# A change to a kernel

A Trainium2 kernel in Tile. Each change is traced through the code before it is run; then its result is given, and at the end why.

## The reference

~~~python
import numpy as np
import jax
import jax.numpy as jnp
def _softmax(x, axis=-1):
    return jax.nn.softmax(x, axis=axis)
def _gelu(x):
    return jax.nn.gelu(x, approximate=True)
def _silu(x):
    return jax.nn.silu(x)
def _sigmoid(x):
    return jax.nn.sigmoid(x)
def _layernorm(x, axis=-1, eps=1e-5):
    m = jnp.mean(x, axis=axis, keepdims=True)
    v = jnp.var(x, axis=axis, keepdims=True)
    return (x - m) / jnp.sqrt(v + eps)
def _scatter_add(tgt, idx, src, axis=0):
    return tgt.at[idx].add(src)
def _segment_sum(src, seg, n):
    return jax.ops.segment_sum(src, seg, n)
kernel_name = 'mk_adj_preln_d1_adj_1024_bb4573'
def setup_inputs(seed: int = 0):
    np.random.seed(seed)
    _w = jnp.asarray
    def _rec_inputs():
        import jax
        import jax.numpy as jnp
        _gk = jax.random.key(seed)
        x = -0.0002928 + 1 * jax.random.normal(jax.random.fold_in(_gk, 1), (2708, 1024), jnp.float32)
        _a = jax.random.bernoulli(jax.random.fold_in(_gk, 2), 0.0014771, (2708, 2708))
        _af = _a.astype(jnp.float32)
        adj = _af
        return x, adj
    x, adj = _rec_inputs()
    def _L0_gnn_setup():
        import jax, jax.numpy as jnp
        import numpy as np
        import math
        SENT_DIM = 1024
        N_SENT = 4096
        key = jax.random.key(seed)
        ks = jax.random.split(key, 8)
        D = SENT_DIM
        s = 1.0 / math.sqrt(D)
        return {'sent_embed': jax.random.normal(ks[0], (N_SENT, D), dtype=jnp.float32), 'adj_tensor': jax.random.randint(ks[1], (N_SENT, N_SENT), 0, 2).astype(jnp.float32), 'W_q': jax.random.uniform(ks[2], (D, D), jnp.float32, -s, s), 'b_q': jax.random.uniform(ks[3], (D,), jnp.float32, -s, s), 'W_k': jax.random.uniform(ks[4], (D, D), jnp.float32, -s, s), 'b_k': jax.random.uniform(ks[5], (D,), jnp.float32, -s, s), 'W_v': jax.random.uniform(ks[6], (D, D), jnp.float32, -s, s), 'b_v': jax.random.uniform(ks[7], (D,), jnp.float32, -s, s)}
    _L0_gnn_all = _L0_gnn_setup()
    _L0_gnn_in = {k: v for k, v in _L0_gnn_all.items() if k in ('W_q', 'b_q', 'W_k', 'b_k', 'W_v', 'b_v', )}
    del _L0_gnn_all
    return {
        "x": x,
        "adj": adj,
        "L0_gnn_W_q": _L0_gnn_in["W_q"],
        "L0_gnn_b_q": _L0_gnn_in["b_q"],
        "L0_gnn_W_k": _L0_gnn_in["W_k"],
        "L0_gnn_b_k": _L0_gnn_in["b_k"],
        "L0_gnn_W_v": _L0_gnn_in["W_v"],
        "L0_gnn_b_v": _L0_gnn_in["b_v"],
    }
def reference(x, adj, L0_gnn_W_q, L0_gnn_b_q, L0_gnn_W_k, L0_gnn_b_k, L0_gnn_W_v, L0_gnn_b_v):
    import jax
    import jax.numpy as jnp
    def _L0_gnn_ref(sent_embed, adj_tensor, W_q, b_q, W_k, b_k, W_v, b_v):
        import jax, jax.numpy as jnp
        import numpy as np
        import math
        SENT_DIM = 1024
        N_SENT = 4096
        q = sent_embed @ W_q.T + b_q
        k = sent_embed @ W_k.T + b_k
        v = sent_embed @ W_v.T + b_v
        scale = 1.0 / math.sqrt(sent_embed.shape[-1])
        z = scale * (q @ k.T)
        spare_z = z * adj_tensor
        spare_z = jnp.where(spare_z == 0.0, jnp.asarray(-10000.0, spare_z.dtype), spare_z)
        attn = jax.nn.softmax(spare_z, axis=1)
        out = attn @ v
        return jax.nn.relu(out)
    h = jnp.maximum(_layernorm(x, axis=-1), 0.0)
    x = x + _L0_gnn_ref(h, adj, L0_gnn_W_q, L0_gnn_b_q, L0_gnn_W_k, L0_gnn_b_k, L0_gnn_W_v, L0_gnn_b_v)
    return x
~~~

## The kernel

This version passes the check below. Parts that the changes do not touch are left out, as marked.

~~~python
import math
from contextlib import ExitStack, nullcontext
import concourse.bass as bass
import concourse.tile as tile
from concourse import mybir
from concourse.masks import make_identity
from concourse._compat import with_exitstack
from concourse.expressions import smin
FT = mybir.dt.float32
U32 = mybir.dt.uint32
I32 = mybir.dt.int32
U16 = mybir.dt.uint16
AF = mybir.ActivationFunctionType
ALU = mybir.AluOpType
AX = mybir.AxisListType
P = 128
NB = 512
WQ = 1
EPS = 1e-5
MASKED = -10000.0
SLOTS = 16
PARTS = 4
RATE = 0.0014771
# ... lines 24 to 35 stand in the diff
    pmf = [math.comb(nodes, k) * RATE**k * (1 - RATE) ** (nodes - k) for k in range(SLOTS + 1)]
    counts = []
    for t in range(count):
        k = 1
        while k < SLOTS:
            above = max(0.0, 1.0 - sum(pmf[: k + 1]))
            if n * above < 0.01 if t == 0 else n * above + 4 * math.sqrt(n * above * (1 - above)) <= t * P:
                break
            k += 1
        counts.append(k)
    return counts
@with_exitstack
def tile_preln_masked_attention(
    ctx: ExitStack,
# ... lines 50 to 52 left out
    wq: bass.AP,
    bq: bass.AP,
    wk: bass.AP,
# ... lines 56 to 59 left out
):
    nc = tc.nc
    N, D = x.shape
    DC = D // P
    NH = D // NB
    scale = 1.0 / math.sqrt(D)
    tiles = [(t, min(P, N - t)) for t in range(0, N, P)]
    NT = len(tiles)
    FULL = N // P
    REST = N - FULL * P
    assert REST
    K = slot_counts(EARLY * P, EARLY) + slot_counts(N - EARLY * P, FULL - EARLY) + [0]
    PW = N // PARTS
    assert PW * PARTS == N
    wq_rows = wq.rearrange("o p c w -> o (p c w)")
    wk_rows = wk.rearrange("o p c w -> o (p c w)")
    const = ctx.enter_context(tc.tile_pool(name="const", bufs=1, side="left"))
    dram = ctx.enter_context(tc.tile_pool(name="dram", bufs=1, space=bass.MemoryType.DRAM))
    psum = ctx.enter_context(tc.tile_pool(name="psum", bufs=4, space=bass.MemoryType.PSUM))
    h_dram = dram.tile([N, D], FT, name="h_dram")
    q_dram = dram.tile([EARLY * P, D], FT, name="q_dram")
    q_late = dram.tile([(FULL - EARLY) * P, D], FT, name="q_late")
# ... lines 82 to 85 left out
    parts = [(0, EARLY), (EARLY, NT)]
# ... lines 87 to 94 left out
    before = const.tile([P, P], FT, name="before")
    nc.gpsimd.affine_select(before, ones, pattern=[[1, P]], compare_op=ALU.is_ge, fill=0.0,
                            base=-1, channel_multiplier=-1)
    bq_sb = const.tile([P, DC], FT, name="bq_sb")
    bk_sb = const.tile([P, DC], FT, name="bk_sb")
# ... lines 100 to 113 left out
    past = const.tile([P, NT], FT, name="past")
    zall = const.tile([P, NT, SLOTS], FT, name="zall")
    nc.vector.memset(zall, 1.0)
    some_edge = const.tile([P, NT], FT, name="some_edge")
    nc.vector.memset(some_edge, 1.0)
    for t in EMPTY + (NT - 1,):
        nc.vector.memset(some_edge[:, t:t + 1], 0.0)
    large = const.tile([P, 2], FT, name="large")
    pos_i = const.tile([P, NT], U32, name="pos_i")
    rows_i = const.tile([P, NT], I32, name="rows_i")
    nc.gpsimd.iota(rows_i, pattern=[[P, NT]], base=0, channel_multiplier=1)
# ... lines 125 to 127 left out
    nc.vector.tensor_scalar(past, past, float(N) - 0.5, float(SLOTS + 1), op0=ALU.is_gt, op1=ALU.mult)
    ND = SLOTS + 2
    down_i = const.tile([P, ND], I32, name="down_i")
    nc.gpsimd.iota(down_i, pattern=[[-1, ND]], base=SLOTS, channel_multiplier=0)
    down = const.tile([P, ND], FT, name="down")
    nc.vector.tensor_copy(down, down_i)
    t = 0
    while t < NT:
        e = t
        while e < NT and K[e] == K[t]:
            e += 1
        nc.vector.memset(cap[:, t:e], float(K[t]))
        t = e
    nc.gpsimd.affine_select(cap[:, NT - 2:NT - 1], cap[:, NT - 2:NT - 1], pattern=[[0, 1]], compare_op=ALU.is_ge,
# ... lines 142 to 146 left out
    first = const.tile([P, PARTS, 8], FT, name="first")
    nc.vector.tensor_copy(first, first_i)
    ph = ExitStack()
    core = ph.enter_context(tc.tile_pool(name="core", bufs=1, side="right"))
    M = core.tile([P, 2, 2, 4, NB], FT, name="M")
    work = ph.enter_context(tc.tile_pool(name="work", bufs=3, side="right"))
    stat = ph.enter_context(tc.tile_pool(name="stat", bufs=4, side="right"))
    search = ExitStack()
    edge = search.enter_context(tc.tile_pool(name="edge", bufs=1, side="right"))
    adj_sb = []
    for i in range(3):
        adj_sb.append(edge.tile([P, PARTS, PW + 8], FT, name=f"adj{i}"))
        nc.vector.memset(adj_sb[i][:, :, PW:], 1.0)
    def row_tile(name):
        return work.tile([P, D], FT, tag="row", name=name, bufs=ROWS)
    def stats(group):
        G = len(group)
        mv = stat.tile([P, 4, 2], FT, tag="mv", name="mv")
        if tiles[group[-1]][1] < P:
            nc.vector.memset(mv, 1.0)
        xs = []
        for i, t in enumerate(group):
            t0, n = tiles[t]
            if EARLY + 4 <= t < EARLY + 7:
                xt = work.tile([P, D], FT, tag="q", name=f"x_{t}", bufs=4)
            else:
                xt = row_tile(f"x_{t}")
# ... lines 174 to 188 stand in the diff
        nc.vector.reciprocal(r[:, 1, :G], r[:, 0, :G])
        nc.vector.scalar_tensor_tensor(r[:, 2, :G], var, EPS, r[:, 1, :G], op0=ALU.add, op1=ALU.mult)
# ... lines 191 to 204 stand in the diff
            nc.gpsimd.dma_start(h_dram[t0:t0 + n, :], xt[:n])
            nc.gpsimd.tensor_add(hsum[:n], hsum[:n], xt[:n])
    normed, adj_loads, roots, last_of, kept = {}, [], [], {}, {}
# ... lines 208 to 214 stand in the diff
                with tc.issue_after(roots[-1].ins) if roots else nullcontext():
                    if step[0] == "s":
                        lo, hi = step[1:].split("-")
                        stats(range(int(lo), int(hi) + 1))
                    else:
                        adj_loads.append(edges(int(step[1:])))
    seen = []
    def edges(t):
        t0, n = tiles[t]
        a = adj_sb[t % 3]
        load = nc.sync.dma_start(a[:n, :, :PW], adj[t0:t0 + n, :].rearrange("p (g w) -> p g w", g=PARTS))
        sized = edge.tile([P, PARTS, PW], mybir.dt.uint8, tag="sized", name="sized")
        nc.scalar.activation(sized[:n], a[:n, :, :PW], AF.Abs, accum_out=total[:n, t:t + 1])
        first_t, last_t = next(b for b in BATCHES if b[0] <= t <= b[1])
        G = last_t - first_t + 1
        if t == first_t:
            seen.append(stat.tile([P, 4, PARTS, 8], U32, tag="at", name="at", bufs=2))
# ... lines 232 to 234 left out
        if t == last_t:
            cand = stat.tile([P, 4, PARTS * 8], FT, tag="cand", name="cand", bufs=2)
            flat_at = at[:n, 0:G].rearrange("p t g k -> p t (g k)")
            base = first[:n].rearrange("p g k -> p (g k)").unsqueeze(1).to_broadcast([n, G, PARTS * 8])
            nc.vector.tensor_tensor(cand[:n, 0:G], base, flat_at, op=ALU.subtract)
            nc.vector.scalar_tensor_tensor(cand[:n, 0:G], flat_at, float(PW) - 0.5, cand[:n, 0:G],
                                           op0=ALU.is_lt, op1=ALU.mult)
            for i in range(G):
# ... lines 243 to 246 left out
    def half_turned(xt, s):
        pt = psum.tile([P, 4, P], FT, tag="tp", name="pt")
        for c in range(4):
            k = s * 4 + c
            nc.tensor.transpose(pt[:, c, :], xt[:, k * P:(k + 1) * P], ident)
        return pt
    def turned(xt, name):
        hT = work.tile([P, D], FT, tag="hT", name=f"T_{name}", bufs=2).rearrange("p (c q) -> p c q", q=P)
        for s in range(DC // 4):
            nc.scalar.copy(hT[:, s * 4:(s + 1) * 4, :], half_turned(xt, s))
        return hT
    def seeded(row):
        banks = []
        for h in range(NH):
            banks.append(psum.tile([P, NB], FT, tag="acc", name=f"ps{h}"))
            nc.scalar.copy(banks[h], row[:, h * NB:(h + 1) * NB])
        return banks
    def query(hT, banks, name, first=False, between=(), mid=None):
        q = work.tile([P, D], FT, tag="q", name=f"q_{name}", bufs=4)
        order = [(h, c) for h in range(NH) for c in range(DC)]
        if first:
            order.sort(key=lambda hc: hc[1] >= DC // 2)
        def evict(h):
            nc.scalar.copy(q[:, h * NB:(h + 1) * NB], banks[h])
        for h, c in order:
            if mid is not None and (h, c) == (1, 5):
                evict(0)
                mid(mm)
                follow(between[0])
            mm = nc.tensor.matmul(banks[h], hT[:, c, :], M[:, c // 4, h, c % 4, :], start=False,
                                  stop=(c == DC - 1), skip_group_check=True)
        for h in range(NH) if mid is None else (1,):
            evict(h)
        follow(between[1])
# ... lines 281 to 317 stand in the diff
                wq_sb[o].rearrange("o (p c) -> o p c", c=DC)[:, :, :H]
        def a_tile(o, high, i):
            return wq_sb[o].rearrange("o (p c) -> o c p", c=DC)[:, H * high + i, :]
        def b_half(o, high):
            return wk_sb[o][:, NB:] if high else wk_sb[o][:, :NB]
        def t1_of(o):
# ... lines 324 to 331 stand in the diff
            return dst[:, :, :, half * pw:(half + 1) * pw]
        def taken(bank):
            return bank.rearrange("q (p j c) -> q j c p", j=2, c=4)
        def evicted(bank, g, half, i):
            nc.scalar.activation(place(g, half, i), taken(bank), AF.Copy, scale=scale)
        def joined(bank, g, half, i):
# ... lines 338 to 343 stand in the diff
        for i in range(H):
            cleared = nc.tensor.matmul(Y[i], zeros[:, :P], zeros[:, :NB], start=True, stop=True)
        with tc.issue_after(cleared.ins):
# ... lines 347 to 394 stand in the diff
            pw = P // NH
# ... lines 396 to 402 stand in the diff
            evicted(Y[i], 1, 0, i)
            if i == 1:
# ... lines 405 to 424 stand in the diff
            return nc.gpsimd.indirect_dma_start(out=dst, out_offset=None, in_=src, in_offset=off,
                                                bounds_check=N - 1, oob_is_err=False)
        return nc.gpsimd.indirect_dma_start(out=dst, out_offset=None, in_=src, in_offset=off)
    rows_of = {}
    FIRST = (EARLY - SINGLE) // 2
    def first_rows(n):
        rows_of[FIRST + n] = [row_tile(f"qr_{t}") for t in (EARLY + 2 * n, EARLY + 2 * n + 1)]
        for k, row in enumerate(rows_of[FIRST + n]):
            last = gather(row, h_dram[:, :], EARLY + 2 * n + k, SLOTS, P)
        return last
    def tiles_of(lo, hi):
        return list(enumerate(tiles))[lo:hi]
    def put(lo, hi):
        puts = []
        for t, (t0, n) in tiles_of(lo, hi):
# ... lines 440 to 442 left out
            for other in puts:
                tc.declare_no_dep(put.ins, other.ins, reason="rows of a permutation")
            puts.append(put)
        full = min(hi, FULL)
        loads = [nc.gpsimd.dma_start(ptab[:, lo:full, :],
                                     tab_dram[lo * P:full * P, :].rearrange("(t p) w -> p t w", p=P))]
        if hi > FULL:
            loads.append(nc.gpsimd.dma_start(ptab[:REST, FULL, :], tab_dram[FULL * P:, :]))
        for load in loads:
            for put in puts:
                tc.add_manual_dep(load.ins, put.ins.name,
                                  mybir.DependencyInfo(mybir.DependencyClass.Sync, mybir.DependencyReason.DATA),
                                  reason="every row of the part")
        return loads[-1]
    def sort():
        s1 = row_tile("sort")
        s2 = work.tile([P, D], FT, tag="hT", name="hot", bufs=2)
        found = s1[:, 0:NT * SLOTS].rearrange("p (t s) -> p t s", s=SLOTS)
        nc.vector.tensor_scalar(found, keys, 0.0, None, op0=ALU.is_gt)
        nc.vector.tensor_reduce(deg, found, AX.X, ALU.add)
# ... lines 463 to 466 left out
        W = ND * NT
        hot = s2[:, 0:W]
        for lo, hi in parts:
            n = hi - lo
            nc.vector.tensor_tensor(hot[:, ND * lo:ND * hi].rearrange("p (d t) -> p d t", d=ND),
                                    deg[:, lo:hi].unsqueeze(1).to_broadcast([P, ND, n]),
                                    down.unsqueeze(2).to_broadcast([P, ND, n]), op=ALU.is_equal)
        ps_in = psum.tile([P, NB], FT, tag="tp", name="ps_in")
        nc.tensor.matmul(ps_in[:, :W], before, hot, start=True, stop=True)
        ps_all = psum.tile([P, NB], FT, tag="tp", name="ps_all")
        nc.tensor.matmul(ps_all[:, :W], ones, hot, start=True, stop=True)
        nc.vector.tensor_scalar(tab.bitcast(U32)[:, :, 0:SLOTS], keys, -1.0, float(N), op0=ALU.mult, op1=ALU.add)
# ... lines 479 to 481 left out
        nc.vector.tensor_tensor_scan(run, cnt, cnt, 0.0, op0=ALU.add, op1=ALU.max)
# ... lines 483 to 485 left out
        for lo, hi in parts:
            nc.vector.tensor_reduce(deg[:, lo:hi], run[:, ND * lo:ND * hi].rearrange("p (d t) -> p t d", d=ND),
                                    AX.X, ALU.add)
        placed = nc.vector.tensor_copy(pos_i, deg)
        put(EARLY, NT)
        with tc.issue_after(first_rows(0).ins):
            loaded = put(0, EARLY)
        with tc.issue_after(loaded.ins):
# ... lines 494 to 496 left out
    def blocks(xa, xb, eng=None):
        ops = {}
        def held(name, bank):
            ops[name] = small(name).rearrange("p (c q) -> p c q", q=P)
            nc.scalar.copy(ops[name], bank)
        def put(name, a, b, op, eng=None):
            ops[name] = small(name).rearrange("p (c q) -> p c q", q=P)
            step = (eng or nc.vector).tensor_tensor(ops[name], a, b, op=op)
            if eng is None:
                behind.append(step)
        def upper():
            held("a11", half_turned(xa, 0))
            held("a12", half_turned(xa, 1))
        def lower():
            held("a22", half_turned(xb, 1))
            a21 = half_turned(xb, 0)
            put("s1", ops["a22"], a21, ALU.add)
            put("s3", ops["a11"], a21, ALU.subtract)
            put("s2", ops["s1"], ops["a11"], ALU.subtract, eng)
            put("s4", ops["a12"], ops["s2"], ALU.subtract, eng)
        return ops, upper, lower
    placed = []
    def banks_for(row):
        return_ = []
        for h in range(NH):
            return_.append(psum.tile([P, NB], FT, tag="acc", name=f"ps{h}"))
            nc.scalar.copy(return_[h], row[:, h * NB:(h + 1) * NB])
# ... lines 524 to 530 stand in the diff
    ops_of[0][1]()
    natural_rows(1)
    banks_of = {}
# ... lines 534 to 540 stand in the diff
    nc.scalar.copy(part, ps[:, 0:3])
    nc.vector.tensor_copy(bb_sb, part[:, 0:1])
    nc.vector.tensor_mul(large, part[:, 0:2], part[:, 0:3:2])
# ... lines 544 to 552 stand in the diff
        att = ph.enter_context(tc.tile_pool(name="att", bufs=1, side="right", reuse_waits="tile"))
        for i in range(HIGH):
            slots.append(att.tile([P, D], FT, name=f"g{i}"))
        for c in range(4):
            for k, (i, j) in enumerate(((0, 0), (0, 1), (1, 1), (1, 0))):
# ... lines 558 to 564 stand in the diff
            for c in range(4):
                b11, b12 = slots[2 * c][:, :NB], slots[2 * c][:, NB:]
                b22, b21 = slots[2 * c + 1][:, :NB], slots[2 * c + 1][:, NB:]
                nc.vector.tensor_sub(b11, b12, b11)
                nc.vector.tensor_sub(b12, b22, b12)
                nc.vector.tensor_sub(b22, b22, b11)
                nc.vector.tensor_sub(b21, b21, b22)
                for k, r in enumerate((b11, b22, b12, b21)):
                    nc.sync.dma_start(tv_dram[k][:, c, :], r)
    wanted, g_of, tq, first_q = [], {}, {}, []
    outs = []
    def scatter(y, t, n):
        to = nc.gpsimd.indirect_dma_start(
            out=out, out_offset=bass.IndirectOffsetOnAxis(ap=ptab.bitcast(U32)[:n, t, SLOTS:SLOTS + 1], axis=0),
            in_=y[:n], in_offset=None)
        for other in outs:
            tc.declare_no_dep(to.ins, other.ins, reason="rows of a permutation")
        outs.append(to)
# ... lines 583 to 585 left out
    def fetch(t):
        assert t in formed
        if t not in g_of:
            ask(t)
        tq[t] = work.tile([P, D], FT, tag="hT", name=f"pq_{t}", bufs=2)
        if t < EARLY:
            got = gather(tq[t], q_dram[:, :], t, SLOTS, P)
            if t == order[0]:
                first_q.append(got)
        else:
            nc.gpsimd.dma_start(tq[t], q_late[(t - EARLY) * P:(t - EARLY + 1) * P, :])
    def fill():
        while wanted and free:
            t, s = wanted.pop(0)
            g = free.pop(0)
            with tc.issue_after(first_q[0].ins) if first_q else nullcontext():
                gather(g, h_dram[:, :], t, s, P, skip=True)
            g_of[t].append(g)
    def chained(step):
        with tc.issue_after(chain[-1].ins):
            chain.append(step())
    def scores(t, then):
        k = K[t]
        at[t] = list(range(k))
        for s in range(k):
            fill()
            junk = work.tile([P, D], mybir.dt.uint8, tag="junk", name="junk2", bufs=1)
            chained(lambda: nc.vector.scalar_tensor_tensor(
                junk, g_of[t][s], 1.0, tq[t], op0=ALU.mult, op1=ALU.mult, accum_out=zall[:, t, s:s + 1]))
            if s < k - WIDE:
                free.append(g_of[t][s])
            yield 1.3
        tq.pop(t)
# ... lines 619 to 629 left out
    def weights(t):
# ... lines 631 to 636 left out
        if t in EMPTY:
            assert summed
            nc.vector.memset(w[:, 0:1], MASKED)
            nc.vector.tensor_scalar(coef[:, :k], ok, -1.0, -MASKED, op0=ALU.add, op1=ALU.mult)
            nc.vector.tensor_mul(w[:, 1:1 + k], z, ok)
            nc.vector.tensor_add(w[:, 1:1 + k], w[:, 1:1 + k], coef[:, :k])
            nc.vector.tensor_reduce(m[:, 0:1], w[:, 0:1 + k], AX.X, ALU.max, negate=True)
            nc.scalar.activation(w[:, 0:1 + k], w[:, 0:1 + k], AF.Exp, bias=m[:, 0:1], accum_out=m[:, 1:2])
            nc.vector.scalar_tensor_tensor(m[:, 2:3], w[:, 0:1], float(N - 1 - k), m[:, 1:2], op0=ALU.mult, op1=ALU.add)
            nc.vector.reciprocal(m[:, 3:4], m[:, 2:3])
            nc.vector.tensor_scalar(coef[:, :k], w[:, 1:1 + k], w[:, 0:1], m[:, 3:4], op0=ALU.subtract, op1=ALU.mult)
            nc.vector.tensor_mul(m[:, 2:3], w[:, 0:1], m[:, 3:4])
            nc.scalar.activation(u, hsum, AF.Copy, scale=m[:, 2:3])
        else:
            with tc.issue_after(chain[-1].ins):
                nc.vector.scalar_tensor_tensor(w[:, :k], w[:, :k], 1.0, ok, op0=ALU.mult, op1=ALU.mult, accum_out=m[:, 1:2])
                nc.vector.reciprocal(m[:, 3:4], m[:, 1:2])
                chain.append(nc.vector.tensor_scalar(coef[:, :k], w[:, :k], m[:, 3:4], None, op0=ALU.mult))
            nc.scalar.activation(u, g_of[t][0], AF.Copy, scale=coef[:, at[t][0]:at[t][0] + 1])
            free.append(g_of[t][0])
        us[t] = u, coef
    def sums(t):
        u, coef = us.pop(t)
        for s in range(0 if t in EMPTY else 1, K[t]):
            fill()
            chained(lambda: nc.vector.scalar_tensor_tensor(
                u, g_of[t][s], coef[:, at[t][s]:at[t][s] + 1], u, op0=ALU.mult, op1=ALU.add))
            free.append(g_of[t][s])
            yield 1.3
        fill()
        g_of.pop(t)
# ... lines 668 to 671 left out
        done.add(t)
    def attention(order):
        for t in order[:2]:
            ask(t)
        with tc.issue_after(chain[-1].ins):
            for lo, hi in parts:
                nc.vector.tensor_scalar(valid[:, lo:hi], ptab.bitcast(U32)[:, lo:hi, 0:SLOTS], float(N) - 0.5, NONE,
# ... lines 679 to 681 left out
        fetch(order[0])
        after = order[1:] + [None, None]
        yield from scores(order[0], after[0])
        for i, t in enumerate(order):
            nxt = after[i]
            ahead = nxt is not None and K[t] + K[nxt] <= HIGH + 1
            part = scores(nxt, after[i + 1]) if nxt is not None else iter(())
            if ahead:
                for _ in range(2):
                    yield next(part, 0.0)
            weights(t)
            yield 0.6
            if ahead:
                yield from part
            yield from sums(t)
# ... lines 697 to 703 stand in the diff
    spent, now = [0.0], [0]
    def near(t):
        return any(t in unit[1:] for unit in units[:now[0] + 3] if unit[0] == "o")
    def advance(us):
        spent[0] -= us
        while spent[0] < 0:
            step = next(stream, None)
            if step is None:
                break
            spent[0] += step
    def add_block(bank, a, b, last=True):
        for c in range(4):
            mm = nc.tensor.matmul(bank, a[:, c, :], b[:, c, :], start=False, stop=(c == 3), skip_group_check=True)
        return mm
    opened_of = {}
    def opened(n):
        if n not in banks_of:
            return
        X, Z = banks_of[n]
        ops = ops_of[n][0]
        add_block(X, ops["a11"], M[:, 0, 0])
        Y = psum.tile([P, NB], FT, tag="acc", name="psy")
        nc.scalar.copy(Y, X)
        products.append(add_block(Z, ops["s1"], T[:, 0]))
        p5 = small("p5")
        nc.scalar.copy(p5, Z)
        opened_of[n] = Y, p5
    def multiply(n, results, after):
        X, Z = banks_of.pop(n)
        ops = ops_of.pop(n)[0]
        Y, p5 = opened_of.pop(n)
        after(0)
        after(1)
        products.append(add_block(Y, ops["s2"], T[:, 1]))
        u2 = small("u2")
        nc.scalar.copy(u2, Y)
        after(2)
        add_block(X, ops["a12"], M[:, 1, 0])
        results[0](X)
        after(3)
        add_block(Z, ops["s4"], M[:, 1, 1])
        results[2](Z, u2)
        after(4)
        products.append(add_block(Y, ops["s3"], T[:, 2]))
        results[1](Y, p5)
        after(5)
        if n != FIRST - 1:
            opened(n + 1)
        add_block(Y, ops["a22"], T[:, 3])
        results[3](Y)
        if n == FIRST - 1:
            opened(n + 1)
        after(6)
    lo, hi = slice(0, NB), slice(NB, D)
    def q_results(ta, tb):
        qa = work.tile([P, D], FT, tag="q", name=f"q_{ta}", bufs=4)
        qb = work.tile([P, D], FT, tag="q", name=f"q_{tb}", bufs=4)
        def store(q, t):
            dst = q_dram[t * P:(t + 1) * P, :] if t < EARLY else q_late[(t - EARLY) * P:(t - EARLY + 1) * P, :]
# ... lines 763 to 781 left out
    def o_results(ta, tb):
# ... lines 783 to 789 left out
        def c12(Z, u2):
            nc.vector.tensor_add(u2, Z, u2)
            nc.scalar.activation(ya[:, hi], u2, AF.Relu)
            if ta == NT - 2:
                nc.sync.dma_start(tail_dram, ya[P - 1:, :])
            send(add_x(ya, ta))
            sent.append((ya, ta))
        def c21(Y):
            nc.scalar.activation(yb[:, lo], Y, AF.Relu)
            send(add_x(yb, tb))
            sent.append((yb, tb))
        return c11, c22, c12, c21
    sent = []
    def send(behind):
        while sent:
            y, t = sent.pop(0)
            with tc.issue_after(behind.ins):
                scatter(y, t, P)
    def tail(t):
        n = tiles[t][1]
        y = work.tile([P, D], FT, tag="q", name=f"y_{t}", bufs=4)
# ... lines 811 to 816 left out
    o_pairs = [(order[i], order[i + 1]) for i in range(0, FULL - 1, 2)]
    alone = order[-1]
    units = [("q",) + p for p in q_pairs] + [("o",) + p for p in o_pairs]
    def load_rows(unit):
        kind, *pair = unit
        rows = []
        for t in pair:
            if t in held:
                rows.append(held.pop(t))
                continue
            rows.append(row_tile(f"{kind}r_{t}"))
            if kind == "q":
                gather(rows[-1], h_dram[:, :], t, SLOTS, P)
            else:
                assert t in done, (t, done)
# ... lines 832 to 836 left out
    def all_rows():
        for h in range(NH):
            ps_h = psum.tile([P, NB], FT, tag="tp", name="ps_h")
            nc.tensor.matmul(ps_h, ones, hsum[:, h * NB:(h + 1) * NB], start=True, stop=True)
            nc.scalar.copy(hsum[:, h * NB:(h + 1) * NB], ps_h)
        summed.append(True)
    opened(0)
    for n, unit in enumerate(units):
        kind, ta, tb = unit
        now[0] = n
        if n == FIRST:
            ordered.enter_context(tc.manual_schedule(engines={mybir.EngineType.DVE}))
        if FIRST - 1 <= n <= FIRST + 2:
            i, j = ((0, 0), (0, 1), (1, 0), (1, 1))[n - FIRST + 1]
            nc.sync.dma_start(m_dram[i, j], M[:, i, j])
        share = (20.0 if kind == "q" else 19.0) / 7
# ... lines 853 to 859 stand in the diff
                ts_of_wv()
            if n == FIRST - 1 and i == 5:
                chain.append(behind[-1])
                next(stream)
            if n == FIRST - 1 and i == 6:
                chain.append(behind[-1])
            if (n, i) >= (FIRST, 0):
                advance(share)
            if nxt is not None:
                if i == (3 if n == FIRST - 1 else 0):
                    ops_of[n + 1] = blocks(*rows_of[n + 1], nc.gpsimd if n + 1 < FIRST - 1 else None)
                    ops_of[n + 1][1]()
                if i == (4 if n == FIRST - 1 else 2):
                    ops_of[n + 1][2]()
                    rows_of.pop(n + 1)
                    if n == last_q - 1:
                        all_rows()
                if i == 3:
                    banks_of[n + 1] = banks_for(bp_sb)
                if i == 2 and n + 2 < FIRST:
                    natural_rows(n + 2)
                if i == (2 if n == FIRST else 4) and n + 2 >= FIRST and n + 2 < len(units) and n + 2 not in rows_of:
# ... lines 882 to 884 left out
            if (n, i) in steps_at:
                follow(steps_at[n, i])
# ... lines 887 to 891 left out
            for k, at in enumerate(((0, 0), (0, 1), (0, 3), (0, 4), (0, 5), (0, 6), (1, 2))):
                if (n - last_q, i) == at:
                    place, src = ((M[:, 0, 0], of_wv(0, 0)), (T[:, 0], tv_dram[0]), (T[:, 1], tv_dram[1]),
                                  (M[:, 1, 0], of_wv(1, 0)), (M[:, 1, 1], of_wv(1, 1)), (T[:, 2], tv_dram[2]),
                                  (T[:, 3], tv_dram[3]))[k]
# ... lines 897 to 901 left out
    zs = work.tile([P, D], FT, tag="hT", name="zs", bufs=2)
    z1, z2 = zs[:, 0:NT * SLOTS], zs[:, NT * SLOTS:2 * NT * SLOTS]
    flat = zall.rearrange("p t s -> p (t s)")
    with tc.issue_after(chain[-1].ins):
        nc.vector.scalar_tensor_tensor(z1, flat, 0.0, valid.rearrange("p t s -> p (t s)"), op0=ALU.is_equal, op1=ALU.mult)
        nc.vector.tensor_mul(z2, flat, flat)
        nc.vector.scalar_tensor_tensor(z1, z2, FAR * FAR, z1, op0=ALU.is_gt, op1=ALU.add)
        nc.vector.tensor_reduce(many, z1, AX.X, ALU.add)
        nc.vector.scalar_tensor_tensor(some_edge, ptab[:, :, SLOTS + 1], 0.0, some_edge, op0=ALU.is_equal, op1=ALU.mult)
# ... lines 911 to 914 left out
        nc.vector.tensor_reduce(deg[:, 0:1], cap, AX.X, ALU.add)
        nc.vector.tensor_add(many, many, deg[:, 0:1])
    ps_f = psum.tile([P, NB], FT, tag="tp", name="ps_f")
    nc.tensor.matmul(ps_f[:, 0:1], ones, many, start=True, stop=True)
    nc.vector.tensor_copy(flag, ps_f[:, 0:1])
    half_i = stat.tile([P, NH], U32, tag="half_i", name="half_i", bufs=1)
    for h in range(NH):
        nc.vector.tensor_scalar(half_i[:, h:h + 1], ptab.bitcast(U32)[:, alone, SLOTS:SLOTS + 1], float(NH), float(h),
                                op0=ALU.mult, op1=ALU.add)
    def scatter_half(h, cols):
        to = nc.gpsimd.indirect_dma_start(
            out=out.rearrange("n (h w) -> (n h) w", h=NH),
            out_offset=bass.IndirectOffsetOnAxis(ap=half_i[:, h:h + 1], axis=0), in_=y[:, cols], in_offset=None)
        for other in outs:
            tc.declare_no_dep(to.ins, other.ins, reason="rows of a permutation")
# ... lines 930 to 935 left out
    X, Z = banks_for(bp_sb)
# ... lines 937 to 950 left out
    with tc.If(some > 0):
        with tc.tile_pool(name="big", bufs=1, side="right") as big, tc.tile_pool(
            name="gen", bufs=1, side="right"
        ) as gen:
            hT = big.tile([P, DC, N], FT, name="hT_all")
# ... lines 956 to 980 left out
                    pt = psum.tile([P, 4, P], FT, tag="tp", name="g_pt")
# ... lines 982 to 985 left out
            with tc.For_i(0, NT) as i:
                r0 = nc.snap(smin(i * P, N - P))
# ... lines 988 to 992 left out
                    pt = psum.tile([P, 4, P], FT, tag="tp", name="g_ph")
# ... lines 994 to 996 left out
                junk = gen.tile([P, D], FT, tag="junk", name="g_junk")
                nc.vector.scalar_tensor_tensor(junk, ht, 1.0, c_sb, op0=ALU.mult, op1=ALU.mult,
                                               accum_out=q[:, D:D + 1])
# ... lines 1000 to 1018 left out
                    pt = psum.tile([P, 4, P], FT, tag="tp", name="g_pq")
# ... lines 1020 to 1036 left out
                    pt = psum.tile([P, 4, P], FT, tag="tp", name="g_pp")
# ... lines 1038 to 1050 left out
                    pt = psum.tile([P, 4, P], FT, tag="tp", name="g_pu")
                    nc.tensor.transpose(pt[:, 0, :], u[:, k * P:(k + 1) * P], ident)
                    nc.vector.tensor_copy(qT[:, k, :], pt[:, 0, :])
                y = gen.tile([P, D], FT, tag="junk", name="g_y")
# ... lines 1055 to 1081 left out
def kernel(**inputs):
# ... lines 1083 to 1089 left out
    for name, a in _layouts(inputs).items():
        a = _np.ascontiguousarray(a)
        arrays[f"in_{name}_dram"] = a
        args.append(nc.dram_tensor(f"in_{name}_dram", a.shape, _mybir.dt.from_np(a.dtype), kind="ExternalInput").ap())
# ... lines 1094 to 1098 left out
~~~

## The check

Each version is built for the chip and then run in the instruction-level simulator with its race detector on. The run must end, and the outputs must be finite and agree with the reference within bounds. A version can fail by a data race, a semaphore race, a deadlock, NaN or inf, wrong values, a read of memory that it has not written, or a refusal by the build. The simulator fills memory that was never written with NaN and refuses most reads of bytes that still belong to an earlier tile. Tile gives a tile its slot at its first write; tiles of one tag take their slots in the order in which the code first writes them, while other ready work may be reordered; a deadlock over slots is found when the kernel is built.

## Change 1, to the kernel above

~~~diff
--- before.py
+++ after.py
@@ -24,12 +24,14 @@
 TW = 18
 ROWS = 7
 HIGH = 11
-EMPTY = (12, 20)
-EARLY = 13
+EMPTY = (10, 20)
+EARLY = 11
 SINGLE = 1
 NONE = 1e-30
 FAR = 20.0
 WIDE = 8
+LIGHT = 3
+ROOT = 32
 BATCHES = ((0, 3), (4, 7), (8, 11), (12, 15), (16, 19), (20, 20), (21, 21))
 def slot_counts(n, count):
     nodes = 2708
@@ -174,15 +176,24 @@
             if t < EARLY:
                 kept[t] = xt
             nc.sync.dma_start(xt[:n], x[t0:t0 + n, :])
+            xs.append(xt)
+            if t < LIGHT:
+                continue
             st = stat.tile([P, NH, 6], FT, tag="st", name="st")
             for s in range(NH):
                 nc.vector.bn_stats(st[:n, s, :], xt[:n, s * NB:(s + 1) * NB])
             nc.vector.bn_aggr(mv[:n, i, :], st[:n].rearrange("p s k -> p (s k)"))
-            xs.append(xt)
         normed[group[0]] = group, xs, mv
+    def moments(t):
+        group, xs, mv = normed[0]
+        i = t - group[0]
+        junk = work.tile([P, D], mybir.dt.uint8, tag="junk", name="junk_x", bufs=1)
+        nc.scalar.activation(junk, xs[i], AF.Copy, scale=-1.0 / (ROOT * D), accum_out=mv[:, i, 0:1])
+        nc.scalar.activation(junk, xs[i], AF.Square, scale=1.0 / ROOT, bias=mv[:, i, 0:1], accum_out=mv[:, i, 1:2])
     def root(first):
         group, xs, mv = normed.pop(first)
         G = len(group)
+        down = float(ROOT) if group[0] < LIGHT else -1.0
         mean, var = mv[:, :G, 0], mv[:, :G, 1]
         r = stat.tile([P, 5, 4], FT, tag="r", name="r")
         nc.scalar.activation(r[:, 0, :G], var, AF.Sqrt, bias=eps)
@@ -191,14 +202,16 @@
         nc.vector.tensor_mul(r[:, 2, :G], r[:, 2, :G], r[:, 1, :G])
         nc.vector.tensor_scalar(r[:, 2, :G], r[:, 2, :G], -0.5, 1.5, op0=ALU.mult, op1=ALU.add)
         nc.vector.tensor_mul(r[:, 3, :G], r[:, 2, :G], r[:, 1, :G])
-        last = nc.vector.scalar_tensor_tensor(r[:, 4, :G], mean, -1.0, r[:, 3, :G], op0=ALU.mult, op1=ALU.mult)
+        last = nc.vector.scalar_tensor_tensor(r[:, 4, :G], mean, down, r[:, 3, :G], op0=ALU.mult, op1=ALU.mult)
         normed[group[0]] = group, xs, r
         last_of[group[0]] = last
-    def apply(first):
-        group, xs, r = normed.pop(first)
+    def apply(first, only=range(4)):
+        group, xs, r = normed[first]
         if 5 <= group[0] < EARLY:
             roots.append(last_of[group[0]])
         for i, t in enumerate(group):
+            if i not in only:
+                continue
             t0, n = tiles[t]
             xt = xs[i]
             nc.scalar.activation(xt[:n], xt[:n], AF.Relu, bias=r[:n, 4, i:i + 1], scale=r[:n, 3, i:i + 1])
@@ -208,7 +221,10 @@
     def follow(steps):
         for step in steps.split():
             if step[0] == "a":
-                apply(int(step[1:]))
+                first, *only = step[1:].split(".")
+                apply(int(first), *[range(int(o[0]), int(o[-1]) + 1) for o in only])
+            elif step[0] == "m":
+                moments(int(step[1:]))
             elif step[0] == "r":
                 root(int(step[1:]))
             else:
@@ -281,37 +297,27 @@
         return q
     ordered = ExitStack()
     ordered.enter_context(tc.manual_schedule(engines={mybir.EngineType.Activation}))
+    low = ExitStack()
+    tp = low.enter_context(tc.tile_pool(name="tp", bufs=1, side="left", reuse_waits="tile"))
+    wlow = tp.tile([P, DC, D], FT, name="wlow")
+    T = wlow.rearrange("p (k a) (b w) -> p k (a b) w", a=2, b=2)
+    H = DC // 2
+    def ts_of_m(*which):
+        flat = M.rearrange("p i j c w -> p i j (c w)")
+        t = T.rearrange("p k c w -> p k (c w)")
+        for k in which:
+            a, b = ((flat[:, 0, 1], flat[:, 0, 0]), (flat[:, 1, 1], t[:, 0]), (flat[:, 1, 1], flat[:, 0, 1]),
+                    (flat[:, 1, 0], t[:, 1]))[k]
+            nc.vector.tensor_sub(t[:, k], a, b)
     with tc.tile_pool(name="w", bufs=1, side="left") as wp:
         nc.gpsimd.dma_start(bk_sb, bk)
         nc.gpsimd.dma_start(bq_sb, bq)
-        wq_sb, wk_sb = [], []
+        wq_sb = [wlow[:, o] for o in range(H)] + [wp.tile([P, D], FT, name=f"wq{o}") for o in range(H, DC)]
+        wk_sb = [wlow[:, H + o] for o in range(H)] + [wp.tile([P, D], FT, name=f"wk{o}") for o in range(H, DC)]
         for o in range(DC):
-            wq_sb.append(wp.tile([P, D], FT, name=f"wq{o}"))
             nc.sync.dma_start(wq_sb[o], wq_rows[o * P:(o + 1) * P, :])
-            wk_sb.append(wp.tile([P, D], FT, name=f"wk{o}"))
             for part in (slice(0, NB), slice(NB, D)) if o == 0 else (slice(0, D),):
                 nc.scalar.dma_start(wk_sb[o][:, part], wk_rows[o * P:(o + 1) * P, part])
-        acc_b = work.tile([P, D], FT, tag="q", name="acc_b", bufs=4)
-        for o in range(DC):
-            if o == 0:
-                nc.vector.tensor_scalar(acc_b, wk_sb[o], bq_sb[:, 0:1], scale, op0=ALU.mult, op1=ALU.mult)
-                nc.vector.tensor_scalar(bq_sb, bq_sb, scale, None, op0=ALU.mult)
-                nc.vector.tensor_scalar(bk_sb, bk_sb, scale, None, op0=ALU.mult)
-            else:
-                nc.vector.scalar_tensor_tensor(acc_b, wk_sb[o], bq_sb[:, o:o + 1], acc_b, op0=ALU.mult, op1=ALU.add)
-        bb = stat.tile([P, DC], FT, tag="bb", name="bb", bufs=1)
-        part = stat.tile([P, 3], FT, tag="part", name="part", bufs=1)
-        sq = stat.tile([P, DC], FT, tag="sq", name="sq", bufs=1)
-        nc.vector.tensor_mul(bb, bq_sb, bk_sb)
-        nc.vector.tensor_reduce(part[:, 0:1], bb, AX.X, ALU.add)
-        nc.vector.tensor_scalar(part[:, 0:1], part[:, 0:1], 1.0 / scale, None, op0=ALU.mult)
-        nc.vector.tensor_mul(bb, bk_sb, bk_sb)
-        nc.vector.tensor_reduce(part[:, 1:2], bb, AX.X, ALU.add)
-        def squares(lo, hi):
-            for o in range(lo, hi):
-                junk = work.tile([P, D], mybir.dt.uint8, tag="junk", name="junk_w", bufs=1)
-                nc.scalar.activation(junk, wq_sb[o], AF.Square, accum_out=sq[:, o:o + 1])
-        H = DC // 2
         t1 = [work.tile([P, D], FT, tag="hT", name=f"t1_{k}", bufs=2) for k in range(2)]
         def a_half(o, high):
             return wq_sb[o].rearrange("o (p c) -> o p c", c=DC)[:, :, H:] if high else \
@@ -324,8 +330,9 @@
             return t1[o // 2][:, o % 2 * NB:(o % 2 + 1) * NB]
         def term(bank, i, a, b, first=False, only=range(H)):
             for o in only:
-                nc.tensor.matmul(bank, a_tile(o + H * a[0], a[1], i), b(o), start=first and o == 0,
-                                 stop=(o == H - 1), skip_group_check=True)
+                mm = nc.tensor.matmul(bank, a_tile(o + H * a[0], a[1], i), b(o), start=first and o == 0,
+                                      stop=(o == H - 1), skip_group_check=True)
+            return mm
         def place(g, half, i):
             dst = M[:, g, :, i, :].rearrange("q j (c p) -> q j c p", p=P)
             pw = P // NH
@@ -338,6 +345,34 @@
             for j in range(2):
                 nc.vector.scalar_tensor_tensor(place(g, half, i)[:, j], taken(bank)[:, j], scale,
                                                place(g, half, i)[:, j], op0=ALU.mult, op1=ALU.add)
+        acc_b = work.tile([P, D], FT, tag="q", name="acc_b", bufs=4)
+        bb = stat.tile([P, DC], FT, tag="bb", name="bb", bufs=1)
+        part = stat.tile([P, 3], FT, tag="part", name="part", bufs=1)
+        sq = stat.tile([P, DC], FT, tag="sq", name="sq", bufs=1)
+        with tc.manual_schedule(engines={mybir.EngineType.DVE}):
+            nc.vector.tensor_scalar(bq_sb, bq_sb, scale, None, op0=ALU.mult)
+            nc.vector.tensor_scalar(bk_sb, bk_sb, scale, None, op0=ALU.mult)
+            nc.vector.tensor_mul(bb, bq_sb, bk_sb)
+            nc.vector.tensor_reduce(part[:, 0:1], bb, AX.X, ALU.add)
+            nc.vector.tensor_scalar(part[:, 0:1], part[:, 0:1], 1.0 / scale, None, op0=ALU.mult)
+            nc.vector.tensor_mul(bb, bk_sb, bk_sb)
+            nc.vector.tensor_reduce(part[:, 1:2], bb, AX.X, ALU.add)
+            for o in range(DC):
+                if o == 0:
+                    nc.vector.tensor_scalar(acc_b, wk_sb[o], bq_sb[:, 0:1], None, op0=ALU.mult)
+                else:
+                    nc.vector.scalar_tensor_tensor(acc_b, wk_sb[o], bq_sb[:, o:o + 1], acc_b, op0=ALU.mult, op1=ALU.add)
+                if o < H:
+                    nc.vector.tensor_sub(t1_of(o), b_half(o, 1), b_half(o, 0))
+                else:
+                    k = o - H
+                    nc.vector.tensor_add(a_half(k, 1), a_half(k, 1), a_half(o, 1))
+                    nc.vector.tensor_sub(a_half(k, 0), a_half(k, 1), a_half(k, 0))
+                    formed_t = nc.vector.tensor_sub(b_half(k, 0), b_half(o, 1), t1_of(k))
+        def squares(lo, hi):
+            for o in range(lo, hi):
+                junk = work.tile([P, D], mybir.dt.uint8, tag="junk", name="junk_w", bufs=1)
+                nc.scalar.activation(junk, wq_sb[o], AF.Square, accum_out=sq[:, o:o + 1])
         X = [psum.tile([P, NB], FT, tag="acc", name=f"ps_x{i}") for i in range(H)]
         Y = [psum.tile([P, NB], FT, tag="tp", name=f"ps_y{i}") for i in range(H)]
         zeros = hsum.bitcast(mybir.dt.bfloat16)
@@ -347,48 +382,48 @@
             for o in range(H):
                 for i in range(H):
                     term(X[i], i, (0, 0), lambda o: b_half(o, 0), first=True, only=(o,))
-        squares(0, 1)
+        squares(0, H)
         for i in range(H):
             nc.scalar.copy(Y[i], X[i])
-        squares(1, DC)
+        squares(H, DC)
         for o in range(2):
             for i in range(H):
                 term(X[i], i, (1, 0), lambda o: b_half(o + H, 0), only=(o,))
         for i in range(H):
-            term(X[i], i, (1, 0), lambda o: b_half(o + H, 0), only=(2, 3))
+            p2 = term(X[i], i, (1, 0), lambda o: b_half(o + H, 0), only=(2, 3))
             evicted(X[i], 0, 0, i)
-        for o in range(H):
-            nc.vector.tensor_sub(t1_of(o), b_half(o, 1), b_half(o, 0))
-            nc.vector.tensor_add(a_half(o, 1), a_half(o, 1), a_half(o + H, 1))
-        for o in range(H):
-            nc.vector.tensor_sub(a_half(o, 0), a_half(o, 1), a_half(o, 0))
-            nc.vector.tensor_sub(b_half(o, 0), b_half(o + H, 1), t1_of(o))
+        with tc.issue_after(formed_t.ins):
+            for o in range(H):
+                nc.gpsimd.tensor_sub(b_half(o, 1), b_half(o + H, 1), b_half(o, 1))
+            for o in range(H):
+                nc.gpsimd.tensor_sub(a_half(o + H, 0), a_half(o + H, 0), a_half(o, 0))
+        follow("s11-14 e0 r11")
+        with tc.issue_after(last_of[11].ins):
+            for o in range(H):
+                nc.gpsimd.tensor_sub(b_half(o + H, 0), b_half(o + H, 0), b_half(o, 0))
+        follow("e1 a11")
         nc.vector.tensor_reduce(part[:, 2:3], sq, AX.X, ALU.add)
-        follow("s0-2 e0 r0 s13-16 a0 r13")
         Z = [psum.tile([P, NB], FT, tag="acc", name=f"ps_z{i}") for i in range(H)]
         for i in range(H):
-            term(Z[i], i, (0, 1), t1_of, first=True)
+            p5 = term(Z[i], i, (0, 1), t1_of, first=True)
             evicted(Z[i], 1, 1, i)
-        for o in range(H):
-            nc.vector.tensor_sub(a_half(o + H, 0), a_half(o + H, 0), a_half(o, 0))
-        follow("e1 a13")
+        with tc.issue_after(p5.ins):
+            for o in range(H):
+                nc.gpsimd.tensor_sub(a_half(o, 1), a_half(o + H, 1), a_half(o, 0))
+        follow("s15-18")
         for i in range(H):
             term(Y[i], i, (0, 0), lambda o: b_half(o, 0))
             evicted(Y[i], 0, 1, i)
-        for o in range(H):
-            nc.vector.tensor_sub(a_half(o, 1), a_half(o + H, 1), a_half(o, 0))
-            nc.vector.tensor_sub(b_half(o, 1), b_half(o + H, 1), b_half(o, 1))
-        follow("e2 s17-20 r17 e3")
+            follow(("e2", "r15", "a15.0", "a15.1-3 s19-21 e3")[i])
+        for i in range(H):
+            term(Y[i], i, (0, 1), lambda o: b_half(o, 1))
+            joined(Y[i], 1, 1, i)
+        follow("r19 e4 s0-2 a19 m0 m1 m2 e5")
         for i in range(H):
             term(Z[i], i, (1, 0), lambda o: b_half(o + H, 1))
             joined(Z[i], 0, 1, i)
-        for o in range(H):
-            nc.vector.tensor_sub(b_half(o + H, 0), b_half(o + H, 0), b_half(o, 0))
-        follow("a17 e4 s21-21 r21")
-        for i in range(H):
-            term(Y[i], i, (0, 1), lambda o: b_half(o, 1))
-            joined(Y[i], 1, 1, i)
-        follow("e5 a21 e6")
+        follow("r0 a0 s3-4 e6")
+        ts_of_m(0, 1, 2)
         for half in range(NH):
             ps = psum.tile([P, NB], FT, tag="acc", name="ps_v")
             nc.tensor.matmul(ps, ones, acc_b[:, half * NB:(half + 1) * NB], start=True, stop=True)
@@ -396,7 +431,6 @@
             nc.scalar.copy(bp_sb.rearrange("q (c p) -> q c p", c=DC)[:, :, half * pw:(half + 1) * pw],
                            ps.rearrange("q (p c) -> q c p", c=DC))
         nc.sync.dma_start(bp_dram, bp_sb[0:1, :])
-        follow("s3-4 e7")
         hT, banks = {}, []
         for i in range(H):
             term(Y[i], i, (1, 1), lambda o: b_half(o + H, 0))
@@ -405,20 +439,10 @@
                 hT[0] = turned(kept.pop(0), "e0")
             if i == 2:
                 banks.extend(seeded(bp_sb))
-        follow("e8 r3 e9")
-    low = ExitStack()
-    tp = low.enter_context(tc.tile_pool(name="tp", bufs=1, side="left", reuse_waits="tile"))
-    T = tp.tile([P, 4, 4, NB], FT, name="T")
+        follow("e7 r3 a3")
     half = low.enter_context(tc.tile_pool(name="half", bufs=1, side="left", reuse_waits="tile"))
     def small(name):
         return half.tile([P, NB], FT, tag="half", name=name, bufs=14)
-    def ts_of_m(*which):
-        flat = M.rearrange("p i j c w -> p i j (c w)")
-        t = T.rearrange("p k c w -> p k (c w)")
-        for k in which:
-            a, b = ((flat[:, 0, 1], flat[:, 0, 0]), (flat[:, 1, 1], t[:, 0]), (flat[:, 1, 1], flat[:, 0, 1]),
-                    (flat[:, 1, 0], t[:, 1]))[k]
-            nc.vector.tensor_sub(t[:, k], a, b)
     def gather(dst, src, t, w, n, skip=False):
         off = bass.IndirectOffsetOnAxis(ap=ptab.bitcast(U32)[:n, t, w:w + 1], axis=0)
         if skip:
@@ -524,7 +548,6 @@
         return return_
     def natural_rows(n):
         rows_of[n] = [kept.pop(t) for t in (SINGLE + 2 * n, SINGLE + 2 * n + 1)]
-    ts_of_m(0, 1)
     nc.vector.tensor_sub(bp_sb[:, NB:], bp_sb[:, NB:], bp_sb[:, :NB])
     natural_rows(0)
     ops_of = {0: blocks(*rows_of.pop(0), nc.gpsimd)}
@@ -534,7 +557,7 @@
     def open_first(mm):
         ops_of[0][2]()
         banks_of[0] = banks_for(bp_sb)
-    q = query(hT.pop(0), banks, "e0", first=True, between=('e10 a3 s5-6', ''), mid=open_first)
+    q = query(hT.pop(0), banks, "e0", first=True, between=('e8 s5-6', ''), mid=open_first)
     nc.scalar.dma_start(q_dram[0:P, :], q)
     ps = psum.tile([P, NB], FT, tag="tp", name="ps_b")
     nc.tensor.matmul(ps[:, 0:3], ones, part, start=True, stop=True)
@@ -544,9 +567,9 @@
     nc.vector.tensor_scalar(large[:, 0:1], large[:, 0:1], 10000.0, None, op0=ALU.is_gt)
     nc.vector.tensor_scalar(large[:, 1:2], large[:, 1:2], 250000.0 / D, None, op0=ALU.is_gt)
     with tc.issue_after(behind[-1].ins):
-        ts_of_m(2, 3)
-    steps_at = {(0, 0): "e11 r5 a5 e12", (0, 3): "s7-8 e13 r7", (1, 0): "a7 e14 s9-10 e15", (1, 3): "e16 r9 a9 e17",
-                (2, 0): "e18 s11-12 e19", (2, 3): "r11 a11 e20 e21"}
+        ts_of_m(3)
+    steps_at = {(0, 0): "e9 r5 a5 e10", (0, 3): "s7-8 e11 r7 e12", (1, 0): "a7 e13 s9-10 e14", (1, 3): "e15 r9 a9 e16",
+                (2, 0): "e17 e18 e19", (2, 3): "e20 e21"}
     slots, free = [], []
     def searched():
         search.close()
@@ -558,7 +581,7 @@
                 nc.sync.dma_start(slots[2 * c + k // 2][:, k % 2 * NB:(k % 2 + 1) * NB], wv[j][:, i * 4 + c, :])
         for i in range(8, HIGH):
             nc.gpsimd.memset(slots[i], 0.0)
-        assert len(adj_loads) == NT and not normed
+        assert len(adj_loads) == NT
         free.extend(slots + [M.rearrange("p i j (a c) w -> p i j a (c w)", a=2)[:, 0, 1, a, :] for a in range(2)])
     def ts_of_wv():
         with tc.issue_after(placed[0].ins):
@@ -697,7 +720,7 @@
             yield from part
     done, held, at, ws, us = set(), {}, {}, {}, {}
     formed = set(range(SINGLE))
-    order = [9, 8, 7, 6, 5, 4, 0, 3, 2, 1, 10, 11, 16, 15, 14, 17, 20, 12, 18, 19, 13]
+    order = [8,7,6,5,4,3,0,2,1,9,14,13,12,15,16,17,20,10,18,19,11]
     assert sorted(order) == list(range(FULL))
     chain = placed
     stream = attention(order)
@@ -853,7 +876,7 @@
         nxt = units[n + 1] if n + 1 < len(units) else None
         results = (q_results if kind == "q" else o_results)(ta, tb)
         def after(i):
-            if (n, i) == (3, 5):
+            if (n, i) == (3, 1):
                 with tc.issue_after(products[-1].ins):
                     placed.append(sort())
                 ordered.close()
~~~

### Trace

1. The hunks in order.
   - EMPTY and EARLY become (10, 20) and 11; LIGHT and ROOT are added.
   - `stats` skips bn for t < 3. `moments` fills `mv` on ScalarE, `root` uses `down`, and `apply` takes `only` and no longer pops.
   - `follow` parses "a15.1-3" and "m".
   - `tp`/`wlow` [128, 8, 1024] moves ahead of pool `w`. T becomes a view of it, holding wq 0-3 and wk 0-3, and `ts_of_m` moves up.
   - `term` returns its last matmul.
   - One DVE-ordered block forms acc_b, t1 and the in-place sums, ahead of the X matmuls.
   - The product order changes, with some subtracts on GpSimd. `ts_of_m(0, 1, 2)` comes before the last product.
   - The follow strings, tile order and sort point (3, 1) change.

2. Moments. The first activation sums -x/(32·1024), giving -mean/32. The second sums (x/32 - mean/32)² over 1024 elements, which is var. `down` = 32 then gives 32·(-mean/32)·rstd = -mean·rstd. The other groups keep -1.0. Group 0 is tiles 0 to 2, and m0, m1 and m2 write `mv[:, 0..2]` before r0 reads them. This arithmetic closes.

3. Step strings.
   - Stats run 11-14, 15-18, 19-21, 0-2, 3-4, 5-6, 7-8, 9-10, so all 22 tiles appear once. Roots are 11, 15, 19, 0, 3, 5, 7, 9.
   - Edges are e0, e1, e2, e3, e4, e5, e6, e7, then e8 in the query, e9 and e10, e11 and e12, e13 and e14, e15 and e16, e17 to e19, e20 and e21. That makes 22 in rising order.
   - "a15.0" gives range(0, 1), and "a15.1-3" gives range(1, 4). The tuple indexed by i has four entries, and H = 4.
   - The new `order` has 21 entries, each of 0 to 20 once. The parsing closes.

4. The alias. T[:, k] covers wlow rows 2k and 2k+1: T0 is wq0 and wq1, T1 is wq2 and wq3, T2 is wk0 and wk1, T3 is wk2 and wk3. Does a later product still need these bytes? The product after `ts_of_m(0, 1, 2)` is `term(Y[i], i, (1, 1), lambda o: b_half(o + H, 0))`, which reads wq 4-7 and wk 4-7, all in pool `w`. The alias itself destroys no operand that is still needed.

5. The inputs of `ts_of_m`. Which writes fill M?
   - `place(g, half, i)` selects `M[:, g, :, i, :]`, split as 4 by 128, and takes 64 of each 128 columns, for both j.
   - The evictions in code order are X to (g 0, half 0), Z to (1, 1), Y to (0, 1), the Y join to (1, 1), and the Z join to (0, 1).
   - `ts_of_m(0, 1, 2)` comes next. Only after it does the last loop do `evicted(Y[i], 1, 0, i)`.
   - For k = 0, the operands M[:, 0, 1] and M[:, 0, 0] have both halves written, so this one closes.
   - For k = 1, the operand is `flat[:, 1, 1]`, that is g = 1, j = 1, all 2048 columns. Columns 64-127 of each 128 come from Z. Columns 0-63 (half 0) have no writer yet.
   - k = 2 reads the same `flat[:, 1, 1]`.

6. Could an earlier write or the scheduler save the read? M is a fresh `core` tile, no memset of it is printed, and the earlier places all name other (g, half) pairs. Program order puts the read before the eviction, so the dependency tracked there is write-after-read: the eviction waits for the subtract. Half of both operands, 1024 of 2048 elements per partition, is therefore unwritten when read. The old code called `ts_of_m(0, 1)` after the last eviction. The fault stands on every schedule.

7. The moved DVE block. For k = 0 it does `tensor_add(a_half(0, 1), ...)`, then `tensor_sub(a_half(0, 0), a_half(0, 1), a_half(0, 0))`, then `tensor_sub(b_half(0, 0), b_half(4, 1), t1_of(0))`. Is the first product written earlier? No: `term(X[i], i, (0, 0), lambda o: b_half(o, 0), first=True, only=(o,))` follows the block in the code, for o = 0, 1, 2 and 3. It reads wq low and wk low after they have been replaced. X then accumulates the product meant for the later Y term instead of A11·B11. `manual_schedule` names DVE, and nothing printed turns the program-order dependency round. `squares(0, H)` also reads the altered wq. These are finite but wrong weights, a second fault.

8. The GpSimd subtracts. All operands are SBUF fp32 views, and no PSUM is touched; the Trainium skill's PSUM page bars GpSimd only from PSUM.
   - `b_half(o, 1)` is rewritten before the Y (0, 1) product reads it.
   - `a_half(o + H, 0)` is rewritten before the Z (1, 0) product, and `b_half(o + H, 0)` before the last.
   - X's terms (1, 0), reading `b_half(o + H, 0)`, come earlier in the code, so that write waits for them.
   - `a_half(o, 1)` is rewritten after the Z (0, 1) product has read it.
   Closed.

9. Slots. The tag `q` with four buffers holds acc_b and x_15 to x_17. The three x tiles end at a15, and acc_b ends with the ps_v matmuls, before the first query result takes a slot. `junk` with one buffer is shared by moments and squares, both on ScalarE. No cycle shows here.

10. bq_sb is now scaled before acc_b uses it, and acc_b's o = 0 term drops its own scale, so the product is unchanged.

11. Ranking. The read of M's g = 1, half 0 by `ts_of_m(1)` is certain on any schedule and is met during the run, before outputs are compared. The wrong first product (step 7) would show only at that comparison. If the simulator let the NaN fill through, T1 and T2 would carry it into the products and NaN would surface instead. The forecast is a failure by reading memory never written.

Verdict before the run: it reads memory that it has not written, or goes out of bounds (chance of passing: 3 in 100).

### Result

The version read memory that it had not written, or went out of bounds.

~~~text
RuntimeError: Attempt to read data for sbuf tensor M_142 (id: 33) accessed memory that's partially uninitialized
~~~

## Trying a fix

Steps 5 and 6 found this: the message's `M_142` is the tile `M`, read by `ts_of_m(1)` and `ts_of_m(2)` before `evicted(Y[i], 1, 0, i)`. Those two must follow that loop. Step 7's early in-place sums are mended too, by moving them behind their readers.

~~~diff
--- before.py
+++ after.py
@@ -365,9 +365,4 @@
                 if o < H:
                     nc.vector.tensor_sub(t1_of(o), b_half(o, 1), b_half(o, 0))
-                else:
-                    k = o - H
-                    nc.vector.tensor_add(a_half(k, 1), a_half(k, 1), a_half(o, 1))
-                    nc.vector.tensor_sub(a_half(k, 0), a_half(k, 1), a_half(k, 0))
-                    formed_t = nc.vector.tensor_sub(b_half(k, 0), b_half(o, 1), t1_of(k))
         def squares(lo, hi):
             for o in range(lo, hi):
@@ -384,4 +379,9 @@
                     term(X[i], i, (0, 0), lambda o: b_half(o, 0), first=True, only=(o,))
         squares(0, H)
+        with tc.manual_schedule(engines={mybir.EngineType.DVE}):
+            for k in range(H):
+                nc.vector.tensor_add(a_half(k, 1), a_half(k, 1), a_half(k + H, 1))
+                nc.vector.tensor_sub(a_half(k, 0), a_half(k, 1), a_half(k, 0))
+                formed_t = nc.vector.tensor_sub(b_half(k, 0), b_half(k + H, 1), t1_of(k))
         for i in range(H):
             nc.scalar.copy(Y[i], X[i])
@@ -424,5 +424,5 @@
             joined(Z[i], 0, 1, i)
         follow("r0 a0 s3-4 e6")
-        ts_of_m(0, 1, 2)
+        ts_of_m(0)
         for half in range(NH):
             ps = psum.tile([P, NB], FT, tag="acc", name="ps_v")
@@ -440,4 +440,5 @@
             if i == 2:
                 banks.extend(seeded(bp_sb))
+        ts_of_m(1, 2)
         follow("e7 r3 a3")
     half = low.enter_context(tc.tile_pool(name="half", bufs=1, side="left", reuse_waits="tile"))
~~~

All of `M` is written in code order before `ts_of_m(1, 2)` reads it. The first product and `squares(0, H)` now read the original halves, since the in-place sums follow them; `acc_b` and `t1` stay early. No tile is added. The risks are a slot deadlock from the altered DVE order, or a third fault in the new tile order or the later, left-out lines that the early stop hid. Chance of passing: 77 in 100.

The patched version passed the check.

The run confirms that the two moves together pass the simulator's check; it was not run on a chip. The patch cures the first fault, and by the code the second, though no run tested the in-place move alone. It gives up forming T1 and T2 before the last product, and in the code the in-place sums no longer interleave with `acc_b`. No slot deadlock or third fault appeared.

## Why change 1 failed

The rule is the code's order of first write and read: a tracked dependency keeps that order and cannot make a read wait for a write that comes later in the code. Before the change, `ts_of_m(0, 1)` stood after the last eviction and `ts_of_m(2, 3)` later still.

The same rule decides step 7's fault: an in-place sum must follow, in the code, every reader of the original operand. Before the change, the first product came ahead of the sums, and so did the `squares` calls.

On a chip (not run) T1 and T2 would be formed from stale SBUF bytes and never formed again, so the output would be harmed.

The trace in hindsight. The forecast was right; step 5 decided it, by listing the (g, half) evictions. Step 6's "Half of both operands" holds only of `flat[:, 1, 1]`, which the subtracts for k = 1 and k = 2 both read: 1024 of its 2048 elements per partition were unwritten. The other operand, `t[:, 0]` for k = 1 and `flat[:, 0, 1]` for k = 2, was fully written. The other counts hold on recount: 22 tiles in stats and edges, 21 in `order`, 8 roots. The result settles step 11's doubt: the read itself was refused. Neither run shows step 7's second fault by itself, but the code does.

To carry over. When a consumer of a tile that is filled in parts is moved up, list each part's writers in code order and compare them with every operand the moved call reads. When in-place updates move up, check which readers still need the original operands.
